# A change to a kernel

A Trainium2 kernel in raw Bass. Each change is traced through the code before it is run; then its result is given, and at the end why.

## The inputs

From the reference program:

~~~python
kernel_name = 'mk_adj_preln_d2_adj_r2_5ba231'
_drawn_inputs = setup_inputs
def setup_inputs(seed: int=0):
    np.random.seed(seed)
    _w = jnp.asarray
    def _rec_inputs():
        import jax
        import jax.numpy as jnp
        _gk = jax.random.key(seed)
        x = -0.0002928 + 1 * jax.random.normal(jax.random.fold_in(_gk, 1), (8, 1024, 256), jnp.float32)
        _a = jax.random.bernoulli(jax.random.fold_in(_gk, 2), 0.00195312, (1024, 1024))
        _a = jnp.logical_or(_a, jnp.swapaxes(_a, -1, -2))
        _a = jnp.logical_or(_a, jnp.eye(1024, dtype=bool))
        adj = _a.astype(jnp.int32)
        return (x, adj)
    x, adj = _rec_inputs()
    def _L0_gnn_setup():
        import jax, jax.numpy as jnp
        import numpy as np
        D_MODEL = 256
        NUM_HEADS = 8
        D_HEAD = D_MODEL // NUM_HEADS
        B, N = (4, 1024)
        key = jax.random.key(seed)
        ks = jax.random.split(key, 10)
        s = 1.0 / np.sqrt(D_MODEL)
        inp = {'h': jax.random.normal(ks[0], (B, N, D_MODEL), dtype=jnp.float32), 'adj': jax.random.randint(ks[1], (N, N), 0, 2, dtype=jnp.int32), 'Wq': jax.random.uniform(ks[2], (D_MODEL, D_MODEL), jnp.float32, -s, s), 'bq': jax.random.uniform(ks[3], (D_MODEL,), jnp.float32, -s, s), 'Wk': jax.random.uniform(ks[4], (D_MODEL, D_MODEL), jnp.float32, -s, s), 'bk': jax.random.uniform(ks[5], (D_MODEL,), jnp.float32, -s, s), 'Wv': jax.random.uniform(ks[6], (D_MODEL, D_MODEL), jnp.float32, -s, s), 'bv': jax.random.uniform(ks[7], (D_MODEL,), jnp.float32, -s, s), 'Wo': jax.random.uniform(ks[8], (D_MODEL, D_MODEL), jnp.float32, -s, s), 'bo': jax.random.uniform(ks[9], (D_MODEL,), jnp.float32, -s, s)}
        return inp
    _L0_gnn_all = _L0_gnn_setup()
    _L0_gnn_in = {k: v for k, v in _L0_gnn_all.items() if k in ('Wq', 'bq', 'Wk', 'bk', 'Wv', 'bv', 'Wo', 'bo')}
    del _L0_gnn_all
    def _L1_gnn_setup():
        import jax, jax.numpy as jnp
        import numpy as np
        B, K, DIN, DOUT = (32, 64, 256, 256)
        key = jax.random.key(seed)
        k1, k2, k3, k4 = jax.random.split(key, 4)
        x = jax.random.normal(k1, (B, K, DIN), dtype=jnp.float32)
        adj = jax.random.randint(k2, (K, K), 0, 2, dtype=jnp.int32)
        W = jax.random.normal(k3, (DOUT, 2 * DIN), dtype=jnp.float32) * 0.02
        b = jax.random.normal(k4, (DOUT,), dtype=jnp.float32) * 0.02
        return {'x': x, 'adj': adj, 'W': W, 'b': b}
    _L1_gnn_all = _L1_gnn_setup()
    _L1_gnn_in = {k: v for k, v in _L1_gnn_all.items() if k in ('W', 'b')}
    del _L1_gnn_all
    return {'x': x, 'adj': adj, 'L0_gnn_Wq': _L0_gnn_in['Wq'], 'L0_gnn_bq': _L0_gnn_in['bq'], 'L0_gnn_Wk': _L0_gnn_in['Wk'], 'L0_gnn_bk': _L0_gnn_in['bk'], 'L0_gnn_Wv': _L0_gnn_in['Wv'], 'L0_gnn_bv': _L0_gnn_in['bv'], 'L0_gnn_Wo': _L0_gnn_in['Wo'], 'L0_gnn_bo': _L0_gnn_in['bo'], 'L1_gnn_W': _L1_gnn_in['W'], 'L1_gnn_b': _L1_gnn_in['b']}
def setup_inputs(seed=0):
    import zlib
    import numpy as np
    out = dict(_drawn_inputs(seed))
    spreads = {}
    factors = {'L0_gnn_Wq': 5.952,
     'L0_gnn_bq': 8.0,
     'L0_gnn_Wk': 5.825,
     'L0_gnn_bk': 8.0,
     'L0_gnn_bv': 2.727}
    for name, (base, spread) in spreads.items():
        noise = np.random.default_rng([zlib.crc32(name.encode()), seed]).standard_normal(out[name].shape)
        drawn = base * np.exp(spread * noise) if base else spread * noise
        out[name] = jnp.asarray(drawn.astype(out[name].dtype))
    for name, factor in factors.items():
        out[name] = (out[name] * factor).astype(out[name].dtype)
    return out
~~~

## The kernel

This version passes the check below. Parts that the changes do not touch are left out, as marked.

~~~python
from contextlib import ExitStack
import concourse.bass as bass
from concourse import mybir
F32 = mybir.dt.float32
F16 = mybir.dt.float16
F8 = mybir.dt.float8e4
BF16 = mybir.dt.bfloat16
I32 = mybir.dt.int32
ALU = mybir.AluOpType
ACT = mybir.ActivationFunctionType
B, N, D = 8, 1024, 256
HEADS, DH = 8, 32
P = 128
NT = N // P
KC = D // P
GH = P // DH
QB = 4
QK_DMAS = 2 * 4
UNITS = HEADS * NT
BLOCKS = UNITS // 8
W_SCALE = 64.0
SCALE = float(DH) ** -0.5
EPS = 1e-5
NEG = -1e30
WQ, WK, WV, WO, WI = 0, D, 2 * D, 3 * D, 4 * D
W_COLS = 6 * D
TERMS = [(0, 0), (0, 1), (1, 0)]
def unit(u):
    return u // 32, u // 8 % QB, u // 2 % GH, u % 2
def block_of(k):
    return k % BLOCKS // QB, k % QB
FRONT = ((22, 25, 27, 29), (30, 33, 35, 37), (36, 39, 41, 43), (42, 45, 47, 49))
TAIL = ((50, 57, 59, 61), (1, 8, 9, 11), (3, 11, 13, 17), (10, 17, 19, 21))
SUMS = (23, 28, 31, 36, 51, 53, 55, 57)
PV = (10, 10, 12, 12, 14, 14, 16, 16)
KT = 6
FRONT_ALONE = (8, 9, 18), (10, 11, 19), (12, 13, 20), (14, 15, 21)
SECOND = 1, 3, 5, 7
LOAD_SECOND_LATE = 12, 13, 14, 15, 16, 17, 18, 19
TAIL_ALONE = (None, (1, 8, 9, 10), (2, 11, 12, 13), (5, 14, 15, 16))
SUMS_ALONE = tuple(range(17, 25))
PV_ALONE = (10, 10, 10, 10, 11, 11, 11, 11)
ADJ = (11, 12, 13, 14, 16, 17, 18, 19)
ADJ_LOADS = (0, 9, 11, 13, 13, 14, 15, 15)
WEIGHTS_HI = 5, 11
WEIGHTS_LO = 8, 13
BIASES = 22
LOAD_SECOND = (4, 6, 8, 10, 13, 15, 17, 19)
LOAD_FIRST = (40, 41, 42, 43, 44, 45, 46, 47), (52, 53, 54, 55, 56, 57, 58, 59)
LOAD_V = 1, 21
LOAD_V_LATE = 6, 21
class Plan:
    def __init__(self, prev, own, front, front_steps=FRONT, tail_steps=TAIL, sums=SUMS, last_pv=PV, steps=UNITS, flip=0,
                 kinds="qkv", second=()):
        self.prev, self.own, self.front = prev, own, front
# ... lines 56 to 75 left out
    def turn_step(self, job):
        return self.front_steps[job[1]][0] if job[0] == "front" else self.tail_steps[job[1]][1]
    def turns_at(self, s):
        done = [self.turn_step(j) - 2 if j[0] == "front" else self.tail_steps[j[1]][0] + 1 for j in self.norms]
        return [i for i, at in enumerate(done) if at == s]
    def fill(self, kind, index):
        return [p[1:] for p in self.pieces].index((kind, index)) + 1
    def last_reader(self, job):
        return self.fill("v", job[1]) if job[0] == "front" else self.fill("m", 2 * job[1] + 1)
    def messages(self, tile):
        return [p[2] for p in self.pieces if p[1] == "m"].index(tile) + 1
    def projected(self, kind, index):
        return self.projections.index((kind, index))
    def piece_at(self, s, kind, offset=0):
        return [p[2] for p in self.pieces if p[0] == s - offset and p[1] == kind]
    def norms_at(self, s, offset):
        return [(i, j) for i, j in enumerate(self.norms) if self.turn_step(j) == s - offset]
    def exists(self, i):
        return self.prev if i < 0 else self.own
    def unit_at(self, s, offset=0):
        return [u for u in (s - offset,) if self.exists(u) and u < UNITS]
    def sums_at(self, s):
        return [k for k in range(-1, BLOCKS) if self.exists(k) and 8 * k + 9 == s]
    def pv_at(self, s, offset=0):
        found = []
        for k in range(-2, BLOCKS):
            tiles = [t for t in range(NT) if 8 * k + (self.last_pv if k == -1 else PV)[t] == s - offset]
            if self.exists(k) and tiles:
                found.append((k, tiles))
        return found
    def blocks_at(self, s, offset):
        return [k for k, tiles in self.pv_at(s, offset) if tiles[-1] == NT - 1]
# ... lines 108 to 131 left out
    def __init__(self, plan, sems, earlier=None):
        self.plan, self.sems = plan, sems
        self.before = earlier.plan if earlier else None
        self.next = None
        if earlier:
            earlier.next = self
        self.base = dict.fromkeys(sems, 0)
        if earlier:
            for name in sems:
                self.base[name] = earlier.base[name] + self.before.totals().get(name, 0)
    def known(self, name, n):
        return n > 0 or self.before is not None and name in self.before.totals()
    def count(self, name, n):
        return self.sems[name], self.base[name] + n
def buffer_before(u):
    u_of_batch = u % UNITS
    if u_of_batch == UNITS - 1:
        return u - UNITS
    return u - 3 if u_of_batch >= 3 else u - 4
def gnn_kernel(nc, x, adj, w_t, b_qk, b_v, b_o, b_msg, ident, qk_dram, v_dram, out):
    qk_other = nc.dram_tensor("qk_other", (2, 2, KC, P, N), F16, kind="Internal").ap()
    v16_dram = nc.dram_tensor("v16_next", (2, (NT - KT) * P, D), F16, kind="Internal").ap()
    with ExitStack() as ctx:
        def sb(name, shape, dt):
            return ctx.enter_context(nc.sbuf_tensor(name, shape, dt))
        def pb(name, shape, dt):
            return ctx.enter_context(nc.psum_tensor(name, shape, dt))
# ... lines 159 to 168 left out
        deg_scaled = sb("deg_scaled", [P, NT], F32)
# ... lines 170 to 194 left out
        m32 = sb("m32", [P, 2, 2 * D], F32)
        base = sb("base", [P, NT, D], F32)
# ... lines 197 to 207 left out
        side_ps = pb("side_ps", [P, 512], F32)
        sems = {}
        def sem(name):
            sems[name] = ctx.enter_context(nc.semaphore(name))
            return sems[name]
# ... lines 213 to 220 left out
        s_degscaled = sem("s_degscaled")
# ... lines 222 to 284 left out
        sems = {name: sem(f"s_{name}") for name in round_sems}
        def x1_of(m):
            return base[:, 2 * m:2 * m + 2, :]
        def rows_of_qk(eng, batch, g, done, which, rows, nodes=slice(0, N)):
            part, to = ((rows // 2, q_op), (rows % 2, k_op))[which]
            eng.dma_start(to[DH * rows:DH * rows + DH, GH * g:GH * g + GH, nodes],
                          qk_of[batch % 2][which, part, g].rearrange("(h p) n -> p h n", p=DH)[:, :, nodes]
                          ).then_inc(done, 16)
        def h_lo(eng, r, order):
            eng.wait_ge(*r.count("hhi", order + 1))
            eng.tensor_tensor(h16[:, 1, :, :], h32[:, :, :], h16[:, 0, :, :],
                              ALU.subtract).then_inc(r.sems["hlo"], 1)
        def halves_of(kind, n):
            return qk16[:, "qk".index(kind) if kind in "qk" else n % 2, :, :, :]
        def qk_lo(eng, r, kind, n):
            halves = halves_of(kind, n)
            eng.wait_ge(*r.count("qkhi", r.plan.projected(kind, n) + 1))
            eng.tensor_tensor(halves[:, 1, :, :], qk32[:, :, :], halves[:, 0, :, :],
                              ALU.subtract).then_inc(r.sems["qklo"], 1)
        def o_lo(eng, r, k):
            g, qb = block_of(k)
            at = slice(2 * P * qb, 2 * P * qb + 2 * P)
            eng.wait_ge(*r.count("ohi", k + 1))
            eng.tensor_tensor(o16[:, 1, g, at], o32[:, :], o16[:, 0, g, at],
                              ALU.subtract).then_inc(r.sems["olo"], 1)
        def copied(plan, kind, index):
            return m32[:, plan.copies.index((kind, index)) % 2, :]
        def message_lo(eng, r, tile):
            copy = m32[:, r.plan.copies.index(("m", tile)) % 2, :]
            eng.wait_ge(*r.count("msghi", r.plan.messages(tile)))
            eng.tensor_tensor(msg16[:, tile, 1, :], copy[:, D:2 * D], msg16[:, tile, 0, :],
                              ALU.subtract).then_inc(r.sems["msglo"], 1)
        def add_own_bias(eng, r, order, tile):
            i = r.plan.messages(tile)
            eng.wait_ge(*r.count("ownbias", i))
            eng.wait_ge(*r.count("relu", order + 1))
            eng.tensor_tensor(base[:, tile, :], base[:, tile, :], own_bias[:, :], ALU.add).then_inc(r.sems["self"], 1)
        def own_terms(eng, r, tile):
            i = r.plan.messages(tile)
            eng.wait_ge(*r.count("m32", i))
            eng.wait_ge(*r.count("self", i))
            eng.tensor_tensor(base[:, tile, :], base[:, tile, :], copied(r.plan, "m", tile)[:, 0:D],
                              ALU.add).then_inc(r.sems["base"], 1)
        def probs_of(u):
            if u % UNITS == UNITS - 1:
                return msg16[:, NT // 2:NT, :, :].rearrange("p t a c -> p (t a c)").bitcast(F32)
            return probs[:, u % UNITS % 3, :]
        def turned_of(r, job):
            if r is SETUP:
                return base[:, 2 * job[1]:2 * job[1] + 2, :].rearrange("p t c -> p (t c)").bitcast(F16).rearrange(
                    "p (a t c n) -> p a t c n", a=2, t=2, c=KC)
            return h_t[:, (r.plan.norms.index(job) + r.plan.flip) % 2, :, :, :, :]
        x_late = msg16[:, NT // 2:NT, :, :].rearrange("p t a c -> p (t a c)").bitcast(F32).rearrange(
            "p (n t c) -> p n t c", n=2, t=2)
        def normed(r, order, job):
            if job[0] == "tail":
                return x1_of(job[1])[:, :, :]
            if r is SETUP and order >= 2:
                return x_late[:, order - 2, :, :]
            return x_in[:, (order + r.plan.flip) % 2, :, :]
        def side_bank(plan, kind, index):
            return side_ps if plan.own or plan.fill(kind, index) % 2 == 0 else s_ps[:, 1, 512:1024]
        x_t = x.rearrange("b (t p) c -> b p t c", p=P)
# ... lines 348 to 354 left out
        SETUP = Round(front_only, sems)
        ROUNDS = [Round(Plan(prev=False, own=True, front=True, second=SECOND), sems, SETUP)]
# ... lines 357 to 361 left out
        REST = Round(Plan(prev=True, own=False, front=False, tail_steps=TAIL_ALONE, sums=SUMS_ALONE,
# ... lines 363 to 365 left out
        def _(sp):
            def load_x(r, i, b):
                kind, n = r.plan.norms[i]
                plan, place = (r.plan, i - 2) if i >= 2 else (r.before, i - 2)
                if plan:
# ... lines 371 to 373 left out
                    else:
                        done = plan.tails.index(m) + 1 - (0 if i >= 2 else len(plan.tails))
                        sp.wait_ge(*r.count("x1done", done))
                batch = b + 1 if kind == "front" else (b if n == 0 else b - 1)
                sp.dma_start(x_in[:, (i + r.plan.flip) % 2, :, :],
                             x_t[bass.ds(batch, 1), :, 2 * n:2 * n + 2, :].rearrange("b p t c -> p (b t) c")
                             ).then_inc(r.sems[("x0", "x1")[(i + r.plan.flip) % 2]], 16)
            def turn_h(r, order):
# ... lines 382 to 385 left out
                elif order >= 2:
                    sp.wait_ge(*r.count("side", r.plan.last_reader(r.plan.norms[order - 2])))
                elif r.before is not SETUP:
                    read = r.before.last_reader(r.before.norms[order - 2])
                    sp.wait_ge(*r.count("side", read - len(r.before.pieces)))
                sp.dma_start_transpose(turned_of(r, r.plan.norms[order]).rearrange("p a t c n -> p (a t c) n"),
                                       h16[:, :, :, :].rearrange("p a t c -> p (a t c)")
                                       ).then_inc(r.sems["ht"], 16)
            def keep_qk(r, n, which, b):
                if n == 0 and r.known("qk1", 0):
                    sp.wait_ge(*r.count("qk1", 0))
                sp.wait_ge(*r.count("qklo", r.plan.projected("qk"[which], n) + 1))
                sp.dma_start(qk_of[(b + 1) % 2][which].rearrange("a g p n -> p (a g) n")[:, :, 2 * P * n:2 * P * n + 2 * P],
                             qk16[:, which, :, :, :].rearrange("p a g n -> p (a g) n")
                             ).then_inc(r.sems[("qkept", "kkept")[which]], 16)
            def keep_group(r, kind, n):
                sp.wait_ge(*r.count("qklo", r.plan.projected(kind, n) + 1))
                for which in range(2):
                    sp.dma_start(qk_of[0][which, :, "fs".index(kind)].rearrange("a p n -> p a n")[:, :, 2 * P * n:2 * P * n + 2 * P],
                                 halves_of(kind, n)[:, :, which, :]).then_inc(r.sems[("qkept", "kkept")[n % 2]], 16)
# ... lines 406 to 418 left out
            def load_qk(batch, g, done, which, rows, nodes=slice(0, N)):
                rows_of_qk(sp, batch, g, done, which, rows, nodes)
            def load_v(r, g):
                sp.wait_ge(*r.count("vkept", 0))
                if r.known("pv", 0):
                    sp.wait_ge(*r.count("pv", (-QB, 0)[g]))
                sp.dma_start(v_op[:, g, :, :], v_rows[:, 0:KT, P * g:P * g + P]).then_inc(r.sems[("vop0", "vop1")[g]], 16)
                sp.dma_start(v_op16[:, g, :, :, :].rearrange("p a t c -> p (a t) c"),
                             v16_rows.rearrange("p a t c -> p (a t) c")[:, :, P * g:P * g + P]
                             ).then_inc(r.sems[("vhop0", "vhop1")[g]], 16)
            def turn_probs(r, u):
                _, _, hh, qt = unit(u % UNITS)
                k = u // 8
                sp.wait_ge(*r.count("plo", u + 1))
                if u % 8 == 0 and r.known("pv", k - 1):
                    sp.wait_ge(*r.count("pv", k - 1))
                sp.dma_start_transpose(
                    probs_t16[:, k % 2, hh, :, :, P * qt:P * qt + P].rearrange("p a t q -> p (a t) q"),
                    probs16[:, u % 4, :, :].rearrange("p a n -> p (a n)")
                ).then_inc(r.sems[f"pt{u % 4}"], 16)
            def store(r, i, b):
                sp.wait_ge(*r.count("result", 2 * i + 2))
                sp.dma_start(out_t[bass.ds(b - 1, 1), :, 2 * i:2 * i + 2, :].rearrange("b p t c -> p (b t) c"),
                             base[:, 2 * i:2 * i + 2, :]).then_inc(r.sems[("stored0", "stored1", "stored", "stored")[i]], 16)
            def load_weights(i):
                at = (slice(0, WV), slice(WV, W_COLS))[i]
                sp.dma_start(w_raw[:, :, at], w_t.rearrange("(c p) n -> p c n", p=P)[:, :, at]).then_inc(s_wload[i], 16)
            def load_adj(t):
                sp.dma_start(adj_raw[:, t, :], adj[P * t:P * t + P, :]).then_inc(s_adjload[t], 16)
            def load_biases():
                sp.dma_start(bias_v, b_v.rearrange("o (c p) -> p (o c)", p=P),
                             allow_slow_non_contiguous=True).then_inc(s_const, 16)
                for to, of in ((bias_o, b_o), (bias_msg, b_msg)):
                    sp.dma_start(to[:, :], of.to_broadcast([P, D])).then_inc(s_const, 16)
            def a_round(r, b):
                for s in range(r.plan.steps):
                    for u in r.plan.unit_at(s, 2):
                        turn_probs(r, u)
                    load_second = LOAD_SECOND_LATE if r.plan.second else LOAD_SECOND
                    if r.plan.own and s in load_second:
                        i = load_second.index(s)
                        if i == 0 and r.plan.second:
                            sp.wait_ge(*r.count("qkept", 64))
                            sp.wait_ge(*r.count("kkept", 64))
                        elif i == 0:
                            sp.wait_ge(*r.count("scores", 0))
                        load_qk(b, 1, r.sems["qk1"], 1 - i // 4, i % 4)
                    for half in range(2):
                        if r.plan.own and r.plan.front and s in LOAD_FIRST[half]:
                            i = LOAD_FIRST[half].index(s)
                            if i == 0:
                                sp.wait_ge(*r.count("qkept", 16 * r.plan.second + 32 * half + 32))
                                sp.wait_ge(*r.count("kkept", 16 * r.plan.second + 32 * half + 32))
                                sp.wait_ge(*r.count("scores", UNITS // 2))
                            load_qk(b + 1, 0, r.sems["qk0"], 1 - i // 4, i % 4, slice(N // 2 * half, N // 2 * half + N // 2))
                    for g in range(KC):
                        if r.plan.own and s == (LOAD_V_LATE if r.plan.second else LOAD_V)[g]:
                            load_v(r, g)
                    for i in r.plan.turns_at(s):
                        if r is SETUP and i < 2:
                            continue
                        if i + 2 < len(r.plan.norms):
                            load_x(r, i + 2, b)
                        elif r.next:
                            load_x(r.next, i + 2 - len(r.plan.norms), b + 1)
                    for order, _ in r.plan.norms_at(s, -1):
                        turn_h(r, order)
                        if r is SETUP and order == 0:
                            load_weights(1)
                    if r is SETUP:
                        for t in range(1, NT):
                            if ADJ_LOADS[t] == s:
                                load_adj(t)
                        if s == ADJ_LOADS[NT - 1]:
                            load_biases()
                    for kind in "fs":
                        for n in r.plan.piece_at(s, kind, 2):
                            keep_group(r, kind, n)
                    for n in r.plan.piece_at(s, "q", 2):
                        keep_qk(r, n, 0, b)
                    for n in r.plan.piece_at(s, "k", 2):
                        keep_qk(r, n, 1, b)
                    for n in r.plan.piece_at(s, "v", 2):
                        keep_v(r, n)
                    if r is SETUP and s == FRONT_ALONE[3][1] + 3:
                        sp.wait_ge(*r.count("qkept", 64))
                        sp.wait_ge(*r.count("kkept", 64))
                        for rows in range(4):
                            load_qk(0, 0, r.sems["qk0"], 0, rows)
                    for i in r.plan.piece_at(s, "a", 2):
                        if i % 2:
                            store(r, i // 2, b)
# ... lines 511 to 522 left out
        def _(pe):
            def adj_transposes(t):
                pe.wait_ge(s_adj16, t + 1)
                if t >= 2:
                    pe.wait_ge(s_adjt, t - 1)
                bank = t_ps[:, t % 2, :].bitcast(F16)
                for j in range(NT):
                    mm = pe.transpose(bank[:, P * j:P * j + P], adj16[:, t % 2, P * j:P * j + P], ident16)
                mm.then_inc(s_adjtp, 1)
# ... lines 532 to 547 left out
            def transposes(r, u):
                pe.wait_ge(*r.count("exp", u + 1))
                for half in range(2):
                    if r.known("copy0", u):
                        pe.wait_ge(*r.count(("copy0", "copy1")[half], u))
                    for j in range(min(4, KT - 4 * half)):
                        k = 4 * half + j
                        mm = pe.transpose(t_ps[:, half, P * j:P * j + P], probs_of(u)[:, P * k:P * k + P],
                                          ident32[:, :])
                    mm.then_inc(r.sems["tp"], 1)
# ... lines 558 to 581 left out
                            mm = pe.matmul(o_ps[at, 0:2 * P], v_op16[:, g, v_part, t - KT, at],
                                           probs_t16[:, k % 2, hh, p_part, t - KT, :],
                                           start=False, stop=(t == NT - 1 and i == 2))
                if tiles[-1] == NT - 1:
                    mm.then_inc(r.sems["pv"], 1)
            def turn_inverse(r, k):
                pe.wait_ge(*r.count("inv", k + 1))
                for qt in range(2):
                    mm = pe.transpose(o_ps[:, 2 * P + P * qt:2 * P + P * qt + P],
                                      inv_sum[:, qt, :, :].rearrange("p h d -> p (h d)"), ident32[:, :])
                mm.then_inc(r.sems["invtp"], 1)
            def bank_read(r, kind, index):
                at = r.plan.fill(kind, index) - (1 if r.plan.own else 2)
                if at < 0:
                    return
                if at == 0:
                    if r.before:
                        pe.wait_ge(*r.count("m32" if r.before.own else "v32", 0))
                    return
                _, before, i = r.plan.pieces[at - 1]
                if before in "qkfs":
                    pe.wait_ge(*r.count("qk32", r.plan.projected(before, i) + 1))
                elif before == "v":
                    pe.wait_ge(*r.count("v32", i + 1))
                elif before == "o":
                    pe.wait_ge(*r.count("x1done", r.plan.tails.index(i) + 1))
                elif before == "m":
                    pe.wait_ge(*r.count("m32", r.plan.messages(i)))
                else:
                    pe.wait_ge(*r.count("sum32", i + 1))
            def q_or_k(r, n, which):
                bank = side_bank(r.plan, "qk"[which], n)
                turned = turned_of(r, ("front", n))
                if which == 0:
                    pe.wait_ge(*r.count("ht", 16 * (r.plan.norms.index(("front", n)) + 1)))
                bank_read(r, "qk"[which], n)
                for g in range(KC):
                    col = (WQ, WK)[which] + P * g
                    for i, (w_part, h_part) in enumerate(TERMS):
                        for c in range(KC):
                            mm = pe.matmul(bank[:, 2 * P * g:2 * P * g + 2 * P], w16[:, w_part, c, col:col + P],
                                           turned[:, h_part, :, c, :], start=(i + c == 0), stop=(i == 2 and c == KC - 1))
                mm.then_inc(r.sems["side"], 1)
            def group_of_q_and_k(r, kind, n):
                bank = side_bank(r.plan, kind, n)
                turned = turned_of(SETUP, ("front", n))
                if kind == "f":
# ... lines 629 to 632 left out
                for which in range(2):
                    col = (WQ, WK)[which] + P * "fs".index(kind)
                    for i, (w_part, h_part) in enumerate(TERMS):
                        for c in range(KC):
                            mm = pe.matmul(bank[:, 2 * P * which:2 * P * which + 2 * P], w16[:, w_part, c, col:col + P],
                                           turned[:, h_part, :, c, :], start=(i + c == 0), stop=(i == 2 and c == KC - 1))
                mm.then_inc(r.sems["side"], 1)
            def v_pair(r, n):
                bank = side_bank(r.plan, "v", n)
# ... lines 642 to 646 left out
                for t in range(2):
                    for i, (h_part, w_part) in enumerate(TERMS):
                        for c in range(KC):
                            mm = pe.matmul(bank[:, D * t:D * t + D], turned[:, h_part, t, c, :],
                                           w16[:, w_part, c, WV:WV + D], start=(i + c == 0),
                                           stop=(i == 2 and c == KC - 1))
                mm.then_inc(r.sems["side"], 1)
            def output_product(r, m):
                bank = side_bank(r.plan, "o", m)
                done = QB + m + 1 - (BLOCKS if m else 0)
                pe.wait_ge(*r.count("ohi", done))
                pe.wait_ge(*r.count("olo", done))
                bank_read(r, "o", m)
                for t in range(2):
                    at = (2 * m + t) * P
                    for i, (o_part, w_part) in enumerate(TERMS):
                        for c in range(KC):
                            mm = pe.matmul(bank[:, D * t:D * t + D], o16[:, o_part, c, at:at + P],
                                           w16[:, w_part, c, WO:WO + D], start=(i + c == 0),
                                           stop=(i == 2 and c == KC - 1))
                mm.then_inc(r.sems["side"], 1)
            def messages(r, tile):
                bank = side_bank(r.plan, "m", tile)
                turned = turned_of(r, ("tail", tile // 2))
                if tile % 2 == 0:
                    pe.wait_ge(*r.count("ht", 16 * (r.plan.norms.index(("tail", tile // 2)) + 1)))
                bank_read(r, "m", tile)
                for i, (h_part, w_part) in enumerate(TERMS):
                    for c in range(KC):
                        mm = pe.matmul(bank[:, :], turned[:, h_part, tile % 2, c, :], w16[:, w_part, c, WI:WI + 2 * D],
                                       start=(i + c == 0), stop=(i == 2 and c == KC - 1))
                mm.then_inc(r.sems["side"], 1)
            def bias_of_v():
                pe.wait_ge(s_biasvhi, 1)
                pe.wait_ge(s_biasvlo, 1)
                for i, (v_part, w_part) in enumerate(TERMS):
                    for c in range(KC):
                        mm = pe.matmul(o_ps[:, 0:D], o16[:, v_part, c, 0:P], w16[:, w_part, c, WO:WO + D],
                                       start=(i + c == 0), stop=(i == 2 and c == KC - 1))
                mm.then_inc(s_biasps, 1)
            def neighbour_sums(r, i):
                bank = side_bank(r.plan, "a", i)
                bank_read(r, "a", i)
                for j in range(NT):
                    if i == 0 and j >= NT // 2:
                        pe.wait_ge(*r.count("msghi", r.plan.messages(j)))
                        pe.wait_ge(*r.count("msglo", r.plan.messages(j)))
                    for part in range(2):
                        mm = pe.matmul(bank[:, 0:D], adj_t[:, j, P * i:P * i + P], msg16[:, j, part, :],
                                       start=(j + part == 0), stop=(j == NT - 1 and part == 1))
                mm.then_inc(r.sems["side"], 1)
# ... lines 698 to 713 left out
            def a_round(r):
                for s in range(r.plan.steps):
                    if r.plan.own:
                        scores(r, s)
                    for u in r.plan.unit_at(s, 2):
                        transposes(r, u)
                    for k, tiles in r.plan.pv_at(s):
                        times_v(r, k, tiles)
                    for k in r.plan.blocks_at(s, 0):
                        turn_inverse(r, k)
                    side(r, s)
                    if r is SETUP and s - 1 in ADJ:
                        adj_transposes(ADJ.index(s - 1))
                    if r is SETUP and s == BIASES:
                        bias_of_v()
# ... lines 729 to 734 left out
        def _(act):
            def adj_float(t):
                act.wait_ge(s_adjload[t], 16)
                if t >= 2:
                    act.wait_ge(s_adjtp, t - 1)
                nc.scalar.activation(adj16[:, t % 2, :], adj_raw[:, t, :], ACT.Copy,
                                     accum_out=deg[:, t:t + 1]).then_inc(s_adj16, 1)
            def weight_hi(i):
                at = (slice(0, WV), slice(WV, W_COLS))[i]
                act.wait_ge(s_wload[i], 16)
                nc.scalar.activation(w16[:, 0, :, at], w_raw[:, :, at], ACT.Copy, scale=W_SCALE).then_inc(s_whi, 1)
            def exponentials(r, u):
                act.wait_ge(*r.count("masked", u + 1))
                at = probs_of(u)
                nc.scalar.activation(at, at, ACT.Exp, bias=neg_max[:, u:u + 1], scale=-1.0,
                                     accum_out=row_sum[:, u:u + 1]).then_inc(r.sems["exp"], 1)
            def copy_half(r, u):
                _, _, hh, qt = unit(u % UNITS)
                act.wait_ge(*r.count("tp", 2 * u + 1))
                if r is ROUNDS[0] and u == 0:
                    act.wait_ge(s_mask, NT)
                nc.scalar.copy(probs_t[:, u // 8 % 2, hh, 0:4, P * qt:P * qt + P],
                               t_ps[:, 0, :].rearrange("p (k q) -> p k q", k=4)).then_inc(r.sems["copy0"], 1)
            def copy_inverse(r, k):
                act.wait_ge(*r.count("invtp", k + 1))
                if r.known("ohi", k):
                    act.wait_ge(*r.count("ohi", k))
                    act.wait_ge(*r.count("olo", k))
                nc.scalar.copy(o32[:, :], o_ps[:, 2 * P:4 * P]).then_inc(r.sems["invt"], 1)
# ... lines 764 to 775 left out
            def copy_qk(r, n, which):
                bank = side_bank(r.plan, "qk"[which], n)
                act.wait_ge(*r.count("side", r.plan.fill("qk"[which], n)))
                done = r.plan.projected("qk"[which], n)
                act.wait_ge(*r.count("qkhi", done))
                act.wait_ge(*r.count("qklo", done))
                for g in range(KC):
                    op = nc.scalar.activation(qk32[:, g, :], bank[:, 2 * P * g:2 * P * g + 2 * P],
                                              ACT.Identity, bias=bias_qk[:, which, g:g + 1],
                                              scale=(SCALE if which == 0 else 1.0) / W_SCALE)
                op.then_inc(r.sems["qk32"], 1)
            def copy_group(r, kind, n):
                bank = side_bank(r.plan, kind, n)
                g = "fs".index(kind)
                act.wait_ge(*r.count("side", r.plan.fill(kind, n)))
                done = r.plan.projected(kind, n)
                if r.known("qkhi", done):
                    act.wait_ge(*r.count("qkhi", done))
                    act.wait_ge(*r.count("qklo", done))
                else:
                    act.wait_ge(s_biases, 1)
# ... lines 797 to 801 left out
            def copy_v(r, n):
                bank = side_bank(r.plan, "v", n)
                act.wait_ge(*r.count("side", r.plan.fill("v", n)))
                copy_buffer_free(r, r.plan.copies.index(("v", n)))
                if 2 * n >= KT:
                    act.wait_ge(*r.count("qkept", 64 + 16 * r.plan.second))
                    nc.scalar.activation(v16[:, 0, :, :].rearrange("p t c -> p (t c)"), bank[:, :], ACT.Copy,
                                         scale=1.0 / W_SCALE).then_inc(r.sems["vhi"], 1)
                nc.scalar.activation(copied(r.plan, "v", n), bank[:, :], ACT.Copy,
                                     scale=1.0 / W_SCALE).then_inc(r.sems["v32"], 1)
            def copy_buffer_free(r, use):
                plan = r.plan if use >= 2 else r.before
                at = r.plan.pieces[r.plan.fill(*r.plan.copies[use]) - 1][0]
                if not plan:
                    return
                kind, i = plan.copies[use - 2]
                if kind == "m":
                    done = plan.messages(i) - (0 if use >= 2 else 2 * len(plan.tails))
                    act.wait_ge(*r.count("base", done))
                    act.wait_ge(*r.count("msglo", done))
                elif kind == "v":
                    if 2 * i < KT:
                        act.wait_ge(*r.count("vkept", 16 * (i + 1) - (0 if use >= 2 else 64)))
                    else:
                        act.wait_ge(*r.count("vlo", 1 - (0 if use >= 2 else 1)))
                else:
                    act.wait_ge(*r.count("result", i + 1 - (0 if use >= 2 else NT)))
            def copy_messages(r, tile):
                bank = side_bank(r.plan, "m", tile)
                use = r.plan.copies.index(("m", tile))
                act.wait_ge(*r.count("side", r.plan.fill("m", tile)))
                copy_buffer_free(r, use)
                if r is ROUNDS[0] and tile == 0:
                    act.wait_ge(s_degscaled, 1)
                nc.scalar.activation(m32[:, use % 2, 0:D], bank[:, 0:D], ACT.Copy, scale=deg_scaled[:, tile:tile + 1])
                nc.scalar.copy(m32[:, use % 2, D:2 * D], bank[:, D:2 * D]).then_inc(r.sems["m32"], 1)
            def spread_own_bias(r, tile):
                i = r.plan.messages(tile)
                if i > 1:
                    act.wait_ge(*r.count("self", i - 1))
                elif r.known("self", 0):
                    act.wait_ge(*r.count("self", 0))
                nc.scalar.activation(own_bias[:, :], bias_msg[:, :], ACT.Copy, scale=deg[:, tile:tile + 1]
                                     ).then_inc(r.sems["ownbias"], 1)
            def copy_sums(r, i):
                bank = side_bank(r.plan, "a", i)
                use = r.plan.copies.index(("a", i))
                act.wait_ge(*r.count("side", r.plan.fill("a", i)))
                copy_buffer_free(r, use)
                nc.scalar.activation(m32[:, use % 2, 0:D], bank[:, 0:D], ACT.Copy,
                                     scale=1.0 / W_SCALE).then_inc(r.sems["sum32"], 1)
            def side(r, s):
                for kind in "fs":
                    for n in r.plan.piece_at(s, kind):
# ... lines 856 to 873 left out
            def a_round(r):
                for s in range(r.plan.steps):
                    for u in r.plan.unit_at(s, 2):
                        copy_half(r, u)
                    for k in r.plan.blocks_at(s, 1):
                        copy_inverse(r, k)
                    if r.plan.own:
                        exponentials(r, s)
                    if r is SETUP and s in WEIGHTS_HI:
                        weight_hi(WEIGHTS_HI.index(s))
                    side(r, s)
                    if r is SETUP and s in ADJ:
                        adj_float(ADJ.index(s))
                    if r is SETUP and s == FRONT_ALONE[3][1] + 4:
                        act.wait_ge(*r.count("qkept", 64))
                        act.wait_ge(*r.count("kkept", 64))
                        for rows in range(4):
                            rows_of_qk(act, 0, 0, r.sems["qk0"], 1, rows)
# ... lines 892 to 896 left out
        def _(dve):
            def adj_turned(t):
                dve.wait_ge(s_adjtp, t + 1)
                nc.vector.tensor_copy(adj_t[:, :, P * t:P * t + P],
                                      t_ps[:, t % 2, :].bitcast(F16).rearrange("p (j q) -> p j q", j=NT),
                                      saturate=False).then_inc(s_adjt, 1)
            def weight_lo(i):
                at = (slice(0, WV), slice(WV, W_COLS))[i]
                dve.wait_ge(s_whi, i + 1)
                nc.vector.scalar_tensor_tensor(out=w16[:, 1, :, at], in0=w_raw[:, :, at], scalar=W_SCALE, in1=w16[:, 0, :, at],
                                               op0=ALU.mult, op1=ALU.subtract).then_inc(s_wlo, 1)
                if i == 0:
                    dve.wait_ge(s_biasqk, 16)
                    nc.vector.tensor_scalar(bias_qk[:, 0, :], bias_qk[:, 0, :], SCALE, None, ALU.mult).then_inc(s_biases, 1)
            def bias_of_v():
                dve.wait_ge(s_const, 16 * 3)
# ... lines 913 to 937 left out
            def copy_half(r, u):
                _, _, hh, qt = unit(u % UNITS)
                dve.wait_ge(*r.count("tp", 2 * u + 2))
                if r is ROUNDS[0] and u == 0:
                    dve.wait_ge(s_mask, NT)
                nc.vector.tensor_copy(probs_t[:, u // 8 % 2, hh, 4:KT, P * qt:P * qt + P],
                                      t_ps[:, 1, 0:(KT - 4) * P].rearrange("p (k q) -> p k q", k=KT - 4)
                                      ).then_inc(r.sems["copy1"], 1)
            def probs_hi(r, u):
                turned = f"pt{u % 4}"
                dve.wait_ge(*r.count("exp", u + 1))
                if r.known(turned, u // 4):
                    dve.wait_ge(*r.count(turned, 16 * (u // 4)))
                nc.vector.tensor_copy(probs16[:, u % 4, 0, :], probs_of(u)[:, KT * P:N]).then_inc(r.sems["phi"], 1)
            def inverse_sums(r, k):
                dve.wait_ge(*r.count("exp", 8 * k + 8))
                if r.known("inv", k):
                    dve.wait_ge(*r.count("inv", k))
                at = 8 * (k % BLOCKS)
                nc.vector.reciprocal(inv_unit[:, :], row_sum[:, at:at + 8]).then_inc(r.sems["invunit"], 1)
            def normalise(r, k):
                g, qb = block_of(k)
                at = slice(2 * P * qb, 2 * P * qb + 2 * P)
                dve.wait_ge(*r.count("invt", k + 1))
                nc.vector.tensor_tensor(o32[:, :], o_ps[:, 0:2 * P], o32[:, :], ALU.mult).then_inc(r.sems["o32"], 1)
                dve.wait_ge(*r.count("o32", k + 1))
                nc.vector.tensor_copy(o16[:, 0, g, at], o32[:, :]).then_inc(r.sems["ohi"], 1)
# ... lines 965 to 977 left out
            def negative_mean(r, order):
                at = slice(2 * order, 2 * order + 2)
                dve.wait_ge(*r.count("rstd", order + 1))
                nc.vector.scalar_tensor_tensor(out=neg_mean[:, at], in0=mean_var[:, at, 0], scalar=-1.0,
                                               in1=rstd[:, at], op0=ALU.mult, op1=ALU.mult).then_inc(r.sems["negmean"], 1)
            def h_hi(r, order):
                dve.wait_ge(*r.count("relu", order + 1))
                if r.known("ht", order):
                    dve.wait_ge(*r.count("ht", 16 * order))
                nc.vector.tensor_copy(h16[:, 0, :, :], h32[:, :, :]).then_inc(r.sems["hhi"], 1)
# ... lines 988 to 1000 left out
            def first_residual(r, m):
                bank = side_bank(r.plan, "o", m)
                order = r.plan.tails.index(m)
                norm = r.plan.norms.index(("tail", m))
                dve.wait_ge(*r.count("side", r.plan.fill("o", m)))
                dve.wait_ge(*r.count("xbias", order + 1))
                if m == 0 and r.plan.prev:
                    dve.wait_ge(*r.count("stored0", 16))
                elif m == 1 and r.known("stored1", 0):
                    dve.wait_ge(*r.count("stored1", 0))
                elif m and r.known("stored", 0):
                    dve.wait_ge(*r.count("stored", 0))
                nc.vector.scalar_tensor_tensor(
                    out=x1_of(m)[:, :, :], in0=bank[:, :].rearrange("p (t c) -> p t c", t=2),
                    scalar=1.0 / W_SCALE, in1=x_in[:, (norm + r.plan.flip) % 2, :, :], op0=ALU.mult, op1=ALU.add).then_inc(r.sems["x1done"], 1)
                dve.wait_ge(*r.count("x1done", order + 1))
            def message_hi(r, tile):
                dve.wait_ge(*r.count("m32", r.plan.messages(tile)))
                copy = m32[:, r.plan.copies.index(("m", tile)) % 2, :]
                nc.vector.tensor_copy(msg16[:, tile, 0, :], copy[:, D:2 * D]).then_inc(r.sems["msghi"], 1)
            def side(r, s):
                for k in r.plan.blocks_at(s, 1):
                    normalise(r, k)
                    if not r.plan.own:
                        o_lo(dve, r, k)
                for order, job in r.plan.norms_at(s, -6):
                    statistics(r, order, job)
                for order, _ in r.plan.norms_at(s, -5):
                    negative_mean(r, order)
                for order, _ in r.plan.norms_at(s, r.plan.split):
                    h_hi(r, order)
                    if not r.plan.own:
                        h_lo(dve, r, order)
                for kind in "fsqk":
                    for n in r.plan.piece_at(s, kind, 1):
                        qk_hi(r, kind, n)
                        if not r.plan.own:
                            qk_lo(dve, r, kind, n)
                for tile in r.plan.piece_at(s, "m", 1):
                    message_hi(r, tile)
                    if not r.plan.own:
                        message_lo(dve, r, tile)
                        own_terms(dve, r, tile)
                for m in r.plan.piece_at(s, "o"):
                    first_residual(r, m)
            def a_round(r):
                for s in range(r.plan.steps):
                    if r.plan.own:
                        mask_scores(r, s)
                    if r is SETUP and s in WEIGHTS_LO:
                        weight_lo(WEIGHTS_LO.index(s))
                    if r is SETUP and s == BIASES:
                        bias_of_v()
                    for k in r.plan.sums_at(s):
                        inverse_sums(r, k)
                    for u in r.plan.unit_at(s, 2):
                        copy_half(r, u)
                    for u in r.plan.unit_at(s, 1):
                        probs_hi(r, u)
                    side(r, s)
                    if r is SETUP and s - 1 in ADJ:
                        adj_turned(ADJ.index(s - 1))
# ... lines 1063 to 1069 left out
        def _(pool):
            def inverse_deviation(r, order):
                at = slice(2 * order, 2 * order + 2)
                pool.wait_ge(*r.count("moments", 2 * order + 2))
                nc.gpsimd.tensor_scalar(var_eps[:, at], mean_var[:, at, 1], 1.0, EPS, ALU.mult,
                                        ALU.add).then_inc(r.sems["vareps"], 1)
                pool.wait_ge(*r.count("vareps", order + 1))
                nc.gpsimd.tensor_tensor(rstd[:, at], var_eps[:, at], minus_half[:, :], ALU.pow).then_inc(r.sems["rstd"], 1)
            def adj_mask(t):
                pool.wait_ge(s_adjload[t], 16)
                nc.gpsimd.tensor_scalar(mask_add[:, t, :], adj_raw[:, t, :], 0.0, NEG, ALU.is_equal,
                                        ALU.mult).then_inc(s_mask, 1)
            def repeat_inverse(r, k):
                pool.wait_ge(*r.count("invunit", k + 1))
                if r.known("olo", k):
                    pool.wait_ge(*r.count("ohi", k))
                    pool.wait_ge(*r.count("olo", k))
                units = inv_unit[:, :].rearrange("p (h q) -> p q h", q=2)
                nc.gpsimd.tensor_copy(inv_sum[:, :, :, :],
                                      units[:, :, :, None].to_broadcast([P, 2, GH, DH])).then_inc(r.sems["inv"], 1)
            def v_lo(r, n):
                pool.wait_ge(*r.count("v32", n + 1))
                pool.wait_ge(*r.count("vhi", 1))
                nc.gpsimd.tensor_tensor(v16[:, 1, :, :], copied(r.plan, "v", n).rearrange("p (t c) -> p t c", t=2),
                                        v16[:, 0, :, :], ALU.subtract).then_inc(r.sems["vlo"], 1)
            def x_bias(r, m):
                norm = r.plan.norms.index(("tail", m))
                pool.wait_ge(*r.count(("x0", "x1")[(norm + r.plan.flip) % 2], 16 * (norm // 2 + 1)))
                if r is ROUNDS[0] and m == 0:
                    pool.wait_ge(s_biaso, 1)
                for t in range(2):
                    op = nc.gpsimd.tensor_tensor(x_in[:, (norm + r.plan.flip) % 2, t, :], x_in[:, (norm + r.plan.flip) % 2, t, :], bias_o[:, :],
                                                 ALU.add)
                op.then_inc(r.sems["xbias"], 1)
            def probs_lo(r, u):
                pool.wait_ge(*r.count("phi", u + 1))
                nc.gpsimd.tensor_tensor(probs16[:, u % 4, 1, :], probs_of(u)[:, KT * P:N], probs16[:, u % 4, 0, :],
                                        ALU.subtract).then_inc(r.sems["plo"], 1)
            def result(r, i):
                pool.wait_ge(*r.count("sum32", i + 1))
                if i == 0:
                    pool.wait_ge(*r.count("base", r.plan.messages(NT - 1)))
                nc.gpsimd.tensor_tensor(base[:, i, :], base[:, i, :], m32[:, r.plan.copies.index(("a", i)) % 2, 0:D],
                                        ALU.add).then_inc(r.sems["result"], 1)
            def side(r, s):
                if r.plan.own:
# ... lines 1116 to 1121 left out
                if r.plan.own:
                    for order, _ in r.plan.norms_at(s, r.plan.split):
                        h_lo(pool, r, order)
                    for kind in "sq":
                        for n in r.plan.piece_at(s, kind, 1):
                            qk_lo(pool, r, kind, n)
                for n in r.plan.piece_at(s, "v", 1):
                    if 2 * n >= KT:
                        v_lo(r, n)
                for t in range(2):
                    for order, job in r.plan.norms_at(s, t):
                        if job[0] == "tail":
                            add_own_bias(pool, r, order, 2 * job[1] + t)
                if r.plan.own:
                    for n in r.plan.piece_at(s, "k", 1):
                        qk_lo(pool, r, "k", n)
                    for tile in r.plan.piece_at(s, "m", 1):
                        message_lo(pool, r, tile)
                        own_terms(pool, r, tile)
                for i in r.plan.piece_at(s, "a", 1):
                    result(r, i)
            def a_round(r):
                for s in range(r.plan.steps):
                    for u in r.plan.unit_at(s, 1):
                        probs_lo(r, u)
                    side(r, s)
                    for k in r.plan.sums_at(s):
                        repeat_inverse(r, k)
                    if r is SETUP and s - 1 in ADJ:
                        adj_mask(ADJ.index(s - 1))
            nc.gpsimd.memset(minus_half[:, :], -0.5).then_inc(s_half, 1)
            pool.wait_ge(s_half, 1)
            a_round(SETUP)
            for r in ROUNDS:
                a_round(r)
            a_round(REST)
            for name, value in REST.plan.totals().items():
                pool.wait_ge(*REST.count(name, value))
def kernel(x, adj, L0_gnn_Wq, L0_gnn_bq, L0_gnn_Wk, L0_gnn_bk, L0_gnn_Wv, L0_gnn_bv, L0_gnn_Wo, L0_gnn_bo,
           L1_gnn_W, L1_gnn_b):
# ... lines 1162 to 1164 left out
    W = np.asarray(L1_gnn_W)
# ... lines 1166 to 1175 left out
    args = [nc.dram_tensor(n, a.shape, mybir.dt.from_np(a.dtype), kind="ExternalInput").ap()
            for n, a in arrays.items()]
    qk_dram = nc.dram_tensor("qk_next", (2, 2, KC, P, N), F16, kind="Internal").ap()
    v_dram = nc.dram_tensor("v_next", (N, D), F32, kind="Internal").ap()
    result = nc.dram_tensor("out", (B, N, D), F32, kind="ExternalOutput").ap()
# ... lines 1181 to 1184 left out
~~~

## The check

Each version is built for the chip and then run in the instruction-level simulator with its race detector on. The run must end, and the outputs must be finite and agree with the reference within bounds. A version can fail by a data race, a semaphore race, a deadlock, NaN or inf, wrong values, a read of memory that it has not written, or a refusal by the build. The simulator fills memory that was never written with NaN and refuses most reads of bytes that still belong to an earlier tile. The race detector takes semaphore waits and drains, with what follows from them, as order. Queue order serves between TensorE's matmuls and transposes, except in the row-tile case below; on another engine it does not order a compute instruction's write after an earlier compute instruction's read, whatever the distance. It also counts as data races, when nothing orders them, two engines on one PSUM bank and 32-partition quadrant, reads included; two matmuls from different row tiles of one tiling mode into one bank and quadrant; and two Pool instructions in which different Q7 cores both read or both write the same 16 partitions, the cores being counted from each operand's start partition. A wait on an engine's compute instruction covers its earlier compute instructions. Most reads of SBUF or PSUM bytes last written under another tensor's name are refused, padding included.

## Change 1, to the kernel above

~~~diff
--- before.py
+++ after.py
@@ -320,11 +320,14 @@
             eng.wait_ge(*r.count("relu", order + 1))
             eng.tensor_tensor(base[:, tile, :], base[:, tile, :], own_bias[:, :], ALU.add).then_inc(r.sems["self"], 1)
         def own_terms(eng, r, tile):
+            bank = side_bank(r.plan, "m", tile)
             i = r.plan.messages(tile)
             eng.wait_ge(*r.count("m32", i))
             eng.wait_ge(*r.count("self", i))
-            eng.tensor_tensor(base[:, tile, :], base[:, tile, :], copied(r.plan, "m", tile)[:, 0:D],
-                              ALU.add).then_inc(r.sems["base"], 1)
+            if r is ROUNDS[0] and tile == 0:
+                eng.wait_ge(s_degscaled, 1)
+            eng.scalar_tensor_tensor(out=base[:, tile, :], in0=bank[:, 0:D], scalar=deg_scaled[:, tile:tile + 1],
+                                     in1=base[:, tile, :], op0=ALU.mult, op1=ALU.add).then_inc(r.sems["base"], 1)
         def probs_of(u):
             if u % UNITS == UNITS - 1:
                 return msg16[:, NT // 2:NT, :, :].rearrange("p t a c -> p (t a c)").bitcast(F32)
@@ -597,6 +600,8 @@
                 if at == 0:
                     if r.before:
                         pe.wait_ge(*r.count("m32" if r.before.own else "v32", 0))
+                        if r.before.own:
+                            pe.wait_ge(*r.count("base", 0))
                     return
                 _, before, i = r.plan.pieces[at - 1]
                 if before in "qkfs":
@@ -607,6 +612,7 @@
                     pe.wait_ge(*r.count("x1done", r.plan.tails.index(i) + 1))
                 elif before == "m":
                     pe.wait_ge(*r.count("m32", r.plan.messages(i)))
+                    pe.wait_ge(*r.count("base", r.plan.messages(i)))
                 else:
                     pe.wait_ge(*r.count("sum32", i + 1))
             def q_or_k(r, n, which):
@@ -817,7 +823,6 @@
                 kind, i = plan.copies[use - 2]
                 if kind == "m":
                     done = plan.messages(i) - (0 if use >= 2 else 2 * len(plan.tails))
-                    act.wait_ge(*r.count("base", done))
                     act.wait_ge(*r.count("msglo", done))
                 elif kind == "v":
                     if 2 * i < KT:
@@ -831,9 +836,6 @@
                 use = r.plan.copies.index(("m", tile))
                 act.wait_ge(*r.count("side", r.plan.fill("m", tile)))
                 copy_buffer_free(r, use)
-                if r is ROUNDS[0] and tile == 0:
-                    act.wait_ge(s_degscaled, 1)
-                nc.scalar.activation(m32[:, use % 2, 0:D], bank[:, 0:D], ACT.Copy, scale=deg_scaled[:, tile:tile + 1])
                 nc.scalar.copy(m32[:, use % 2, D:2 * D], bank[:, D:2 * D]).then_inc(r.sems["m32"], 1)
             def spread_own_bias(r, tile):
                 i = r.plan.messages(tile)
@@ -1037,10 +1039,10 @@
                         if not r.plan.own:
                             qk_lo(dve, r, kind, n)
                 for tile in r.plan.piece_at(s, "m", 1):
+                    own_terms(dve, r, tile)
                     message_hi(r, tile)
                     if not r.plan.own:
                         message_lo(dve, r, tile)
-                        own_terms(dve, r, tile)
                 for m in r.plan.piece_at(s, "o"):
                     first_residual(r, m)
             def a_round(r):
@@ -1137,7 +1139,6 @@
                         qk_lo(pool, r, "k", n)
                     for tile in r.plan.piece_at(s, "m", 1):
                         message_lo(pool, r, tile)
-                        own_terms(pool, r, tile)
                 for i in r.plan.piece_at(s, "a", 1):
                     result(r, i)
             def a_round(r):
~~~

### Trace

1. The hunks in order.
 - `own_terms`: now takes `bank` from `side_bank` (PSUM) and `deg_scaled[:, tile:tile+1]`, waits `s_degscaled` once, and computes `base[:, tile, :]` by `scalar_tensor_tensor`.
 - `bank_read`, `at == 0`: PE also waits `base` at the previous round's total.
 - `bank_read`, `before == "m"`: PE also waits `base` at `messages(i)`.
 - `copy_buffer_free`: ACT no longer waits `base`, only `msglo`.
 - `copy_messages`: the scaled copy into `m32[..., 0:D]` and its `s_degscaled` wait go.
 - DVE `side`: `own_terms` runs in every round, before `message_hi`.
 - Pool `side`: `own_terms` goes.

2. Operands. The new instruction has in0 = `bank[:, 0:D]`, [128, 256] fp32 PSUM; in1 = `base[:, tile, :]`, [128, 256] SBUF; a [128, 1] fp32 SBUF scalar; out = in1's bytes. The Trainium skill's PSUM page lets a VectorE instruction take one tensor input from PSUM and does not count pointer scalars. Is any caller still Pool, which cannot touch PSUM? The Pool call is deleted; both kinds of round pass `dve`. The same form is already used in `first_residual` with in0 in PSUM. All operands start at partition 0. Legal.

3. Arithmetic. Before: m32 low half = bank·deg_scaled, then base + that. Now bank·deg_scaled + base, after the same `self` wait. `deg_scaled` is indexed by tile in both. Values agree to rounding.

4. Is `deg_scaled` written before the DVE read? `ROUNDS[0]` has `prev=False`; its only tail is m = 0, since `done = QB + m + 1 - (BLOCKS if m else 0)` sends m ≥ 1 to the preceding batch. Its first message is therefore tile 0 (step 59; DVE at 60), where `s_degscaled >= 1` is waited. Later DVE reads follow that wait. The writer's line is not printed, but the semaphore is the one ACT used for the same bytes.

5. PSUM conflict between ACT and DVE. ACT's remaining copy reads `bank[:, D:2D]`, the same bank and quadrants that DVE reads, and two reads collide as well. DVE waits `m32` at `messages(tile)`, incremented by that very copy. ACT's next read of the bank waits `side` of a later fill, which step 6 puts after DVE. Ordered.

6. PE overwriting the bank under DVE.
 - Own rounds: one bank, predecessor `at = fill - 1`. After the tile 2 message at step 9, `TAIL[3]` puts o of m = 3 at step 10; `bank_read` finds "m", waits `m32` 1 and `base` 1.
 - Round edge: the last piece is the tile 1 message at 61; the next round's fill 1 has `at == 0` and waits the former total of `base`, which includes tile 1.
 - `REST`: two banks, `at = fill - 2`. Fill 1 uses `s_ps`, fill 2 uses `side_ps` with `at == 0` and the same wait; fill n waits for fill n-2, the last user of its bank.
 - `ROUNDS[0]`: `before` is SETUP, not own, with no messages.
Each reuse has a `base` wait.

7. Do the `base` numbers match? DVE adds one per message, in piece order. In a middle round tiles 2 to 7 give 1 to 6 and tiles 0, 1 give 7, 8; `messages(i)` is this count. Increments formerly came from Pool in own rounds and DVE in `REST`; now from DVE alone, strict FIFO by the skill's engine pages. No wait can be met by a rival increment.

8. `m32` reuse without ACT's `base` wait. A message now writes only D:2D; readers are `message_hi` (msghi) and `message_lo`, which waits msghi and increments msglo. ACT waits msglo, covering both. Could a later copy into 0:D overtake an older reader of 0:D, for example `result` two uses back? The message copy between already waited on that use (`result`, `vkept` or `vlo`) on ACT, and ACT continues from there. Nothing reads the unwritten low half for messages: `own_terms` was its only reader. Covered.

9. `base` tiles across engines. `add_own_bias` (Pool) writes, increments `self`; DVE waits `self` at the same index. `result` (Pool) was formerly behind Pool's own `own_terms`; does it now lack a wait? With i == 0 it waits `base` at `messages(7)` = 6, which covers tiles 2 to 7 of this round and, from the preceding round, tiles 0 and 1. Later results follow on Pool. `first_residual` for the next batch waits `stored*`, which follow `result`. Ordered.

10. Deadlock: DVE now waits `self` in own rounds. Tail 1 is (1, 8, 9, 11): Pool adds tile 2 at step 8 and tile 3 at 9; DVE takes them at 10 and 12. Pool step 9 needs `phi` of unit 8, given by DVE at step 9. Pool's `message_lo` of tile 2 at 10 needs msghi, after DVE's `own_terms`, whose `self` came at 8. Tail 2: Pool 11, 12; DVE 14, 18. Tail 3: Pool 17, 18; DVE 20, 22. Tail 0: 57, 58; DVE 60, 62. `REST` tail 1: Pool 8, 9; DVE 10, 11. Always earlier.

11. Deadlock: PE waits on DVE. The tightest place is step 10: PE's o product waits `base` from DVE step 10. Before that, DVE needs scores(10) and transposes(8), both issued by PE ahead of `side`, and exp of unit 9 from ACT step 9. Could a DVE `h_hi` at step 10 need a relu that ACT issues after its copy of this same product? The position of relu and the value of `split` are left out; `o` is not copied by ACT in the printed lines, as `first_residual` reads its bank on DVE. That closes the cycle through ACT at this place. Other messages leave at least two steps before the next piece (11 to 13, 13 to 17, 17 to 19, 21 to 23, 59 to 61).

12. Waits that left ACT. Did `s_degscaled` shelter `spread_own_bias`, which reads `bias_msg` with no printed wait? DVE waits `s_const` at 48 in SETUP, and ACT's later `masked` waits follow DVE work issued after it, long before step 57 of `ROUNDS[0]`. `own_bias` itself is guarded by `self`. `deg` is written on ACT with the `s_adj16` increment; PE waits for that before the transposes behind `s_adjtp`, DVE waits `s_adjtp` in SETUP, and ACT's `masked` waits follow.

13. Forecast. No fault was found. The riskiest access is DVE's read of `side_ps` against ACT and the next fill; `eng.wait_ge(*r.count("m32", i))` and the two new `base` waits in `bank_read` close it. The remaining doubt is the unseen ACT `side` order, so a pass is expected.

Verdict before the run: it passes the check (chance of passing: 88 in 100).

### Result

The version passed the check. It also gave the right result on a Trainium2 chip.

## Why change 1 passed

A near version failed with a data race:

~~~text
PsumBankConflict: PSUM bank conflict (core 0): DVE READ(side_ps) and the earlier Activation READ(side_ps) both use PSUM bank 7, partitions 0-31, and nothing orders them: the earlier instruction is Activation instruction #201 and engine DVE is only synchronized with Activation instructions through #200.
Prior Instruction I-16055 : ACT TensorCopy wait:S[s_vkept]>=112 out=[dt.float32@m32_set+256:[[1024, 128], [1, 256]]] in=[dt.float32@side_ps_set+256:[[512, 128], [1, 256]]]  update:S[s_m32]++1
[cut]
~~~

From that version to this one:

~~~diff
--- before.py
+++ after.py
@@ -323,5 +323,5 @@
             bank = side_bank(r.plan, "m", tile)
             i = r.plan.messages(tile)
-            eng.wait_ge(*r.count("side", r.plan.fill("m", tile)))
+            eng.wait_ge(*r.count("m32", i))
             eng.wait_ge(*r.count("self", i))
             if r is ROUNDS[0] and tile == 0:
~~~

The riskiest access is the new DVE read of `bank[:, 0:D]`. It touches the same PSUM bank, on the same partitions, that ACT reads in `nc.scalar.copy(m32[:, use % 2, D:2 * D], bank[:, D:2 * D])`. The column halves are disjoint, but the Trainium skill's PSUM page counts two engines reading one bank and quadrant at once as a collision.

`eng.wait_ge(*r.count("m32", i))` closes it, because that ACT copy itself increments `m32`. The near version waited there on `side` at the tile's fill. That shows only that PE has filled the bank, so ACT and DVE could both start. Its message names exactly this pair: the DVE read of `side_ps`, and ACT instruction #201, reading `side_ps_set+256` and updating `s_m32`, with DVE synchronized only through #200.

The other edge is PE refilling the bank. The `base` waits added to `bank_read` cover it, both after an "m" piece and at the round edge. `base` is now incremented only by DVE, once per message in piece order, so `messages(i)` is the right count. ACT may drop its own `base` wait because `own_terms`, which increments `base`, no longer reads `m32[..., 0:D]`; `msglo` covers the remaining half.

The trace in hindsight. The forecast was right. Step 5 decided it: DVE waits on the `m32` increment of the very ACT copy that shares the bank, and the near run shows the conflict without it. Step 6 covers the PE refill. One false step: 11, "Other messages leave at least two steps before the next piece"; in `REST`, `TAIL_ALONE` puts messages at 9 and 10, 12 and 13, 15 and 16, one step apart. That is harmless, since with two banks a fill waits for the fill two back. Step 11 also rested on the left-out relu order in ACT `side`, and step 12 on the left-out `mask_scores`. The pass settles the deadlock doubt for this kernel; the chip result was right too.

To carry over. When a second engine starts reading a PSUM bank directly, check that it waits on the other engine's completed read, even of other columns, and not merely on the fill; then check that the next fill waits for both readers.
